# A change to a kernel

A Trainium2 kernel in raw Bass. Each change is traced through the code before it is run; then its result is given, and at the end why.

## The inputs

From the reference program:

~~~python
kernel_name = 'mk_adj_preln_d4_adj_r2_cad9c5'
~~~

The reference program's inputs, by name, type and shape:

~~~text
x: float32 [16, 512, 128]
adj: float32 [512, 512]
L0_gnn_W1: float32 [128, 128]
L0_gnn_b1: float32 [128]
L0_gnn_W2: float32 [128, 128]
L0_gnn_b2: float32 [128]
L1_gnn_Wg0: float32 [128, 128]
L1_gnn_bg0: float32 [128]
L1_gnn_Wg1: float32 [128, 128]
L1_gnn_bg1: float32 [128]
L1_gnn_Wih: float32 [4, 512, 128]
L1_gnn_Whh: float32 [4, 512, 128]
L1_gnn_bih: float32 [4, 512]
L1_gnn_bhh: float32 [4, 512]
L2_gnn_W1: float32 [256, 128]
L2_gnn_b1: float32 [256]
L2_gnn_g1: float32 [256]
L2_gnn_be1: float32 [256]
L2_gnn_W2: float32 [128, 256]
L2_gnn_b2: float32 [128]
L2_gnn_g2: float32 [128]
L2_gnn_be2: float32 [128]
L3_gnn_Wqkv: float32 [128, 384]
L3_gnn_Wo: float32 [128, 128]
~~~

## The kernel

This version passes the check below. Parts that the changes do not touch are left out, as marked.

~~~python
from contextlib import ExitStack, contextmanager
import concourse.bass as bass
from concourse import mybir
F32=mybir.dt.float32
BF16=mybir.dt.bfloat16
ALU=mybir.AluOpType
ACT=mybir.ActivationFunctionType
AX=mybir.AxisListType
P=128
N=512
NT=N//P
class Steps:
    def __init__(self, sem, base=0):
        self.sem, self.base, self.n = sem, base, 0
    def inc(self, ins):
        self.n += 1
        ins.then_inc(self.sem, 1)
# ... lines 18 to 21 left out
def constants(nc, sem, ident, ones, below, sub):
    filled=sem("filled"); shaped=sem("shaped")
    with nc.Block() as block:
        @block.gpsimd
        def _(pool):
# ... lines 27 to 31 left out
            nc.gpsimd.affine_select(out=sub[:],in_=sub[:],compare_op=ALU.is_equal,fill=0.0,base=-1,pattern=[[P,NT],[-1,N]],channel_multiplier=1).then_inc(shaped,1)
# ... lines 33 to 35 left out
        sb1=lambda n,s: c.enter_context(nc.sbuf_tensor(n,s,F32))
# ... lines 37 to 108 left out
PANEL=8
DELTA=1e-12
TINY=1e-30
def panel_block(p): return PANEL*p//P
def panel_lag(p): return (5,4,4,3)[panel_block(p)]
def update_from(p): return (1,1,2,2)[panel_block(p)]
def version(m):
    v=0
    while PANEL*(v+1)+panel_lag(v)<=m: v+=1
    return v
def slot(m):
    return PANEL-1-m%PANEL if m//PANEL%2==0 else PANEL+m%PANEL
def pending(m):
    s=[slot(q) for q in range(max(1,PANEL*version(m)),m)]
    return (min(s),max(s)+1) if s else None
def copies_of(v):
    return sum(NT-panel_block(p) for p in range(v))
def update_tile(m):
    p=m//PANEL-1
    if p<0: return None
    t=panel_block(p)+m%PANEL-update_from(p)
    return (p,t) if m%PANEL>=update_from(p) and t<NT else None
def ends_panel(m): return m>=PANEL and m%PANEL==0
def regime(m):
# ... lines 133 to 145 stand in the diff
    return (NT-1,copies_of(p)) if b+m%PANEL-update_from(p)<NT-1 else (b,copies_of(p)+1)
def tridiagonalise(nc, sem, psum, ident, ones, below, sub, A0, A1_, V, tau, esub):
    with ExitStack() as c:
# ... lines 149 to 155 stand in the diff
        gta=sb1("pairs_rows",[P,N]); gtb=sb1("pairs_rows_neg",[P,N])
        x_ready=sem("x_ready"); turned_ready=sem("pairs_turned_ready"); nrm_ready=sem("norm_part_ready"); gp_ready=sem("pair_parts_ready"); h_ready=sem("sign_ready"); sh_ready=sem("signed_unit_ready"); xm_ready=sem("x_below_ready"); u_ready=sem("beta_ready"); y_ready=sem("y_ready"); c_ready=sem("A_col_ready"); dp_ready=sem("dot_parts_ready"); kap_ready=sem("kappa_ready"); pc_ready=sem("p_col_ready"); w_ready=sem("w_ready"); ds=sem("dve_step"); e_ready=sem("unit_col_ready")
        xrow_ps=sem("xrow_ps"); s2_ps=sem("s2_ps"); sel_ps=sem("rows_ps"); g_ps=sem("pair_dots_ps"); Ax_ps=sem("Ax_ps"); r_ready=sem("inverse_norm_ready"); dot_ps=sem("u_dots_ps"); master=sem("A_in_psum"); gt_ps=sem("pairs_rows_ps"); up_ps=sem("A_updated_ps"); rest_ps=sem("rest_ps")
        root=sem("root"); t2_ready=sem("twice_norm_ready"); s_ready=sem("shift_ready"); ub_ready=sem("bu_ready"); ubh_ready=sem("half_bu_ready"); kept=sem("refl_kept"); gt_copied=sem("pairs_rows_copied"); A_copied=sem("A_copied"); squares=sem("rest_squares")
        MA=psum[0:4]; XR,GT=psum[4:6]
        LAST=N-1; PANELS=N//PANEL; TAIL=(NT-1)*P
        NORM=psum[6]; ROWS=psum[7][:,ROW0-2:ROW0+2+2*SLOTS]
        swapped=lambda a: a.rearrange("p (s e) -> p s e",e=2)[:,:,::-1]
        in_pairs=lambda a: a.rearrange("p (s e) -> p s e",e=2)
# ... lines 165 to 171 stand in the diff
        with nc.Block() as block:
            @block.tensor
            def _(pe):
                pe.wait_ge(x_ready,1)
                for t in range(NT):
                    nc.tensor.matmul(MA[t][:],ident[:],A0[:,t,:],start=True,stop=True).then_inc(master,1)
                def streamed(m, count):
                    t,copies=still_tile(m)
                    if count and copies: pe.wait_ge(A_copied,copies)
                    for _ in range(count):
                        nc.tensor.matmul(psum[t][:],still[:,0:P],still[:],start=False,stop=True,skip_group_check=True)
                def transposed(p):
                    pe.wait_ge(turned_ready,p+1)
                    if p<P//PANEL: pe.wait_ge(y_ready,PANEL*(p+1))
                    for t in range(panel_block(p),NT):
                        ins=nc.tensor.transpose(GT[0:32+SLOTS,t*P:(t+1)*P],turned[:,t,:],ident[:])
                    ins.then_inc(gt_ps,1)
                def updated(p, t):
                    c0=PANEL*p
                    pe.wait_ge(gt_copied,2*p+2)
                    pe.wait_ge(A_copied,copies_of(p))
                    nc.tensor.matmul(MA[t][:,c0:N],gta[:,t*P:(t+1)*P],gtb[:,c0:N],start=False,stop=True,skip_group_check=True).then_inc(up_ps,1)
                def pivot(m): return ident[:,m%P:m%P+1].broadcast_to([P,P])
                def row_selected(m, t):
# ... lines 196 to 218 stand in the diff
                    if r<3:
                        if r==2: product(m,NT-1)
                        else:
                            for t in range(b,NT):
# ... lines 223 to 237 stand in the diff
                        else:
                            pe.wait_ge(y_ready,m)
# ... lines 240 to 260 stand in the diff
                updated(p,NT-1)
                for t in range(NT):
                    pe.wait_ge(squares,t+1)
                    ins=nc.tensor.matmul(XR[:],ones[:],dsub[:,t,:],start=t==0,stop=t==NT-1)
                ins.then_inc(rest_ps,1)
            @block.scalar
            def _(act):
                def pairs_turned(p):
                    lo=G_+SLOTS*(p%2); sl=slice(panel_block(p),NT)
                    act.wait_ge(w_ready,PANEL*(p+1)-1); act.wait_ge(ub_ready,PANEL*(p+1)-1)
                    nc.scalar.copy(turned[:,sl,0:SLOTS],XG[:,sl,lo:lo+SLOTS])
                    nc.scalar.activation(turned[:,sl,32:32+SLOTS].rearrange("p t (s e) -> p t s e",e=2),XG[:,sl,lo:lo+SLOTS].rearrange("p t (s e) -> p t s e",e=2)[:,:,:,::-1],ACT.Copy,scale=-1.0).then_inc(turned_ready,1)
                def rows_copied(p):
                    c0=panel_block(p)*P
                    act.wait_ge(gt_ps,p+1)
                    nc.scalar.copy(gta[0:SLOTS,c0:N],GT[0:SLOTS,c0:N]).then_inc(gt_copied,1)
                    nc.scalar.copy(gtb[0:SLOTS,c0:N],GT[32:32+SLOTS,c0:N]).then_inc(gt_copied,1)
                def tile_copied(p, t):
                    c0=PANEL*(p-p%2)
                    act.wait_ge(up_ps,copies_of(p)+(t-panel_block(p)+1))
                    nc.scalar.copy(A[(p+1)%2][:,t,c0:N],MA[t][:,c0:N]).then_inc(A_copied,1)
                def reflector_kept(q):
                    nc.scalar.copy(tau[:,q-1:q],s[:,q%2,T0:T0+1]).then_inc(kept,1)
                    nc.scalar.copy(esub[:,q-1:q],s[:,q%2,S_:S_+1]).then_inc(kept,1)
                for m in range(1,N):
                    i=m-1; b=m//P; sl=slice(b,NT); u=m%2; U_=G_+2*slot(m); wide=b<NT-1; r=regime(m)
# ... lines 287 to 293 stand in the diff
                    ins=nc.scalar.activation(xm[:,b:b+1],XG[:,b,X_:X_+1],ACT.Copy,scale=below[:,b,i:i+1])
                    if wide: ins=nc.scalar.copy(xm[:,b+1:NT],XG[:,b+1:NT,X_])
                    ins.then_inc(xm_ready,1)
                    if r==0:
                        act.wait_ge(r_ready,m)
                        nc.scalar.activation(s[:,u,T2:T2+1],norm2(m),ACT.Identity,scale=s[:,u,R:R+1],bias=s[:,u,Y:Y+1]).then_inc(t2_ready,1)
# ... lines 300 to 312 stand in the diff
                        ins.then_inc(pc_ready,1)
                    act.wait_ge(u_ready,m)
# ... lines 315 to 321 stand in the diff
                act.wait_ge(A_copied,copies_of(PANELS)); act.wait_ge(kept,2*LAST)
            @block.vector
            def _(v):
                k=Steps(ds)
                def link(ins):
                    k.inc(ins); v.wait_ge(ds,k.at())
                k.inc(nc.vector.memset(XG[:],0.0)); k.inc(nc.vector.memset(tiny[:],TINY)); k.inc(nc.vector.memset(turned[:],0.0)); k.inc(nc.vector.memset(gp[:],0.0)); k.inc(nc.vector.memset(gta[:],0.0)); k.inc(nc.vector.memset(gtb[:],0.0)); k.inc(nc.vector.memset(still[:],0.0))
                for b_ in (V[:],tau[:,N-1:N],esub[:,N-1:N]): k.inc(nc.vector.memset(b_,0.0))
                link(nc.vector.tensor_scalar(dsub[:],sub[:],DELTA,None,ALU.mult))
                link(nc.vector.tensor_tensor(xt[:],sub[:,:,0],below[:,:,0],ALU.add))
                link(nc.vector.tensor_tensor(xt[:],A0[:,:,0],xt[:],ALU.mult))
                nc.vector.tensor_tensor(XG[:,:,X_],xt[:],dsub[:,:,0],ALU.add).then_inc(x_ready,1)
                v.wait_ge(x_ready,1)
                row_at=[0]
                def close(q):
                    w=q%2; sl=slice(q//P,NT); early=TAIL<=q+1<N
                    col=lambda j: s[:,w,j:j+1]
                    w_at=G_+2*slot(q)+1
                    v.wait_ge(ubh_ready,q); v.wait_ge(pc_ready,q)
                    if q==LAST: v.wait_ge(dot_ps,q)
                    nc.vector.scalar_tensor_tensor(out=col(KAP),in0=col(S_),scalar=dots(q)[:,1:2],in1=dots(q)[:,0:1],op0=ALU.mult,op1=ALU.add).then_inc(kap_ready,1)
                    v.wait_ge(kap_ready,q)
                    if early:
                        k.inc(nc.vector.tensor_scalar(col(KAPH),col(KAP),-0.5,None,ALU.mult)); half_at=k.at()
                        v.wait_ge(sel_ps,q+1)
                    nc.vector.scalar_tensor_tensor(out=XG[:,sl,w_at],in0=ubh[:,sl],scalar=col(KAP),in1=XG[:,sl,PC_],op0=ALU.mult,op1=ALU.add).then_inc(w_ready,1)
                    if early:
                        v.wait_ge(ds,half_at)
                        at=4+2*slot(q)
                        k.inc(nc.vector.scalar_tensor_tensor(out=ROWS[:,at:at+1],in0=col(KAPH),scalar=ROWS[:,at+1:at+2],in1=ROWS[:,3:4],op0=ALU.mult,op1=ALU.add)); row_at[0]=k.at()
                def step(m):
                    i=m-1; b=m//P; sl=slice(b,NT); NB=NT-b; u=m%2; a=A[version(m)%2]; L=pending(m); wide=b<NT-1; tiles=pe_tiles(m); r=regime(m)
                    col=lambda j: s[:,u,j:j+1]
                    x,y,cc=XG[:,sl,X_],XG[:,sl,Y_],XG[:,sl,C_]
                    ALPHA=ROWS[:,1:2] if wide else NORM[:,0:1]
                    n2=2*(L[1]-L[0]) if L else 0
                    own=[t for t in range(b,NT) if t not in tiles]
                    pairs=lambda: XG[:,sl,G_+2*L[0]:G_+2*L[1]]
                    longs=list(own) if wide else []
                    done={}
                    def mark(name, ins):
                        k.inc(ins); done[name]=k.at()
                    def after(name):
                        v.wait_ge(ds,done[name])
                    def multiply(count):
                        for _ in range(min(count,len(longs))):
                            t=longs.pop(0)
                            mark("Ax",nc.vector.tensor_tensor_reduce(out=junk[:,t,m:N],in0=XR[:,m:N],in1=a[:,t,m:N],scale=1.0,scalar=0.0,op0=ALU.mult,op1=ALU.add,accum_out=px[:,t:t+1]))
                    def pair_parts():
                        if not L: return
                        v.wait_ge(ub_ready,m-1); v.wait_ge(w_ready,m-1)
                        link(nc.vector.tensor_tensor(prod[:,sl,0:n2],pairs(),x.unsqueeze(2).broadcast_to([P,NB,n2]),ALU.mult))
                        nc.vector.tensor_reduce(gp[:,2+2*L[0]:2+2*L[1]],prod[:,sl,0:n2].rearrange("p t k -> p k t"),AX.X,ALU.add).then_inc(gp_ready,1)
                    def inverse():
                        v.wait_ge(root,m)
                        ins=nc.vector.reciprocal(col(R),col(Y))
                        if r==0: ins.then_inc(r_ready,1)
                        else: mark("R",ins)
                    def sign():
                        if wide: v.wait_ge(sel_ps,m)
                        if wide and L: v.wait_ge(g_ps,m-1)
                        nc.vector.tensor_scalar(col(H),ALPHA,0.0,0.5,ALU.is_ge,ALU.subtract).then_inc(h_ready,1)
                    def twice_norm():
                        after("R")
                        nc.vector.scalar_tensor_tensor(out=col(T2),in0=col(R),scalar=norm2(m),in1=col(Y),op0=ALU.mult,op1=ALU.add).then_inc(t2_ready,1)
                    def shift():
                        v.wait_ge(t2_ready,m); v.wait_ge(h_ready,m)
                        mark("S",nc.vector.tensor_tensor(col(S_),col(T2),col(H),ALU.mult))
                    def by_both():
                        if not L: return
                        v.wait_ge(g_ps,m-1)
                        both=psum[7][:,0:2*ROW0].rearrange("p (q c) -> p q c",c=ROW0)[:,:,2+2*L[0]:2+2*L[1]]
                        mark("cp",nc.vector.tensor_tensor(cprod[:,:,sl,0:n2],pairs().unsqueeze(1).broadcast_to([P,2,NB,n2]),both.unsqueeze(2).broadcast_to([P,2,NB,n2]),ALU.mult))
                    def by_dots():
                        v.wait_ge(g_ps,m-1)
                        mark("cp",nc.vector.tensor_tensor(cprod[:,0,sl,0:n2],pairs(),pair_dots(m)[:,2+2*L[0]:2+2*L[1]].unsqueeze(1).broadcast_to([P,NB,n2]),ALU.mult))
                    def by_rows():
                        if wide: v.wait_ge(sel_ps,m)
                        k.inc(nc.vector.tensor_tensor(cprod[:,1,sl,0:n2],pairs(),ROWS[:,4+2*L[0]:4+2*L[1]].unsqueeze(1).broadcast_to([P,NB,n2]),ALU.mult))
                    def corrections():
# ... lines 402 to 411 stand in the diff
                        k.inc(nc.vector.scalar_tensor_tensor(out=V[:,sl,i],in0=sub[:,sl,i],scalar=col(S_),in1=x,op0=ALU.mult,op1=ALU.add))
                    def less(out, in0, t, q):
                        if L: return nc.vector.tensor_tensor(out,in0,cor[:,q,t],ALU.subtract)
                        return nc.vector.tensor_copy(out,in0)
# ... lines 416 to 425 stand in the diff
                        v.wait_ge(y_ready,m)
                        k.inc(nc.vector.tensor_tensor_reduce(out=sq[:,0,sl],in0=V[:,sl,i],in1=y,scale=1.0,scalar=0.0,op0=ALU.mult,op1=ALU.add,accum_out=dp[:,0:1]))
                        nc.vector.tensor_tensor_reduce(out=sq[:,1,sl],in0=V[:,sl,i],in1=cc,scale=1.0,scalar=0.0,op0=ALU.mult,op1=ALU.add,accum_out=dp[:,1:2]).then_inc(dp_ready,1)
                    def denominator():
                        if r>0: after("S")
                        mark("N2",nc.vector.scalar_tensor_tensor(out=col(N2_),in0=col(S_),scalar=ALPHA,in1=col(S_),op0=ALU.add,op1=ALU.mult))
                    def inverses():
                        after("N2")
                        nc.vector.reciprocal(s[:,u,T0:T0+2],s[:,u,N2_:N2_+2]).then_inc(u_ready,1)
                    def p_column():
                        v.wait_ge(y_ready,m)
                        nc.vector.scalar_tensor_tensor(out=XG[:,sl,PC_],in0=cc,scalar=col(S_),in1=y,op0=ALU.mult,op1=ALU.add).then_inc(pc_ready,1)
                    def y_below():
                        v.wait_ge(y_ready,m)
                        mark("ym",nc.vector.tensor_tensor(ym[:,sl],y,below[:,sl,i],ALU.mult))
                    def x_by_shift():
                        v.wait_ge(xm_ready,m); v.wait_ge(u_ready,m)
                        mark("xq",nc.vector.tensor_tensor(xq[:,sl],xm[:,sl],col(Q).broadcast_to([P,NB]),ALU.mult))
                    def x_scaled():
                        after("xq")
                        mark("xt",nc.vector.tensor_tensor(xt[:,sl],xq[:,sl],col(T0).broadcast_to([P,NB]),ALU.mult))
                    def y_scaled():
# ... lines 448 to 472 stand in the diff
                    if m<LAST:
                        v.wait_ge(dot_ps,m); after("xt")
                        nc.vector.scalar_tensor_tensor(out=XG[:,sl,X_],in0=xt[:,sl],scalar=dots(m)[:,0:1],in1=yq[:,sl],op0=ALU.mult,op1=ALU.subtract).then_inc(x_ready,1)
                for m in range(1,N):
                    if m%64==0: v.wait_ge(ds,k.at()); v.sem_clear(ds); k.n=0
                    step(m)
                close(LAST)
                v.wait_ge(A_copied,copies_of(PANELS)); v.wait_ge(kept,2*LAST); v.wait_ge(ds,k.at())
                v.sem_clear(ds); k.n=0
                rest=junk[:,0]
                for t in range(NT):
                    link(nc.vector.tensor_tensor(dsub[:,t],below[:,t],V[:,t],ALU.mult))
                    nc.vector.tensor_tensor(dsub[:,t],dsub[:,t],dsub[:,t],ALU.mult).then_inc(squares,1)
                v.wait_ge(rest_ps,1)
# ... lines 487 to 493 left out
        sb1=lambda n,s: c.enter_context(nc.sbuf_tensor(n,s,F32))
# ... lines 495 to 538 left out
BLK=8
# ... lines 540 to 548 left out
def eigenvalues(nc, sem, psum, ident, neg_d, neg_e2, bound, k_index, lam, V, tau):
    with ExitStack() as c:
        sb1=lambda n,s: c.enter_context(nc.sbuf_tensor(n,s,F32))
# ... lines 552 to 560 left out
        BLOCKS=N//2//BLK
# ... lines 562 to 567 left out
        with nc.Block() as block:
# ... lines 569 to 574 left out
            def _(pe):
                def less_d(h):
                    xd=XD[h%4]
                    rows=neg_d[:].rearrange("p (a u) -> p a u",u=BLK)[:,h:2*BLOCKS-h:2*BLOCKS-1-2*h,:]
                    nc.tensor.matmul(xd.rearrange("p (d u) k -> p d u k",d=2),ident[:],rows.unsqueeze(3).broadcast_to([P,2,BLK,GRID]),start=True,stop=False)
                def plus_x(h):
                    nc.tensor.matmul(XD[h%4],ident[:],pts[:].unsqueeze(1).broadcast_to([P,2*BLK,GRID]),start=False,stop=True).then_inc(xd_ready,1)
# ... lines 582 to 608 left out
                def sweep(s):
# ... lines 610 to 614 left out
                    for h in range(BLOCKS):
# ... lines 616 to 618 left out
                        nc.tensor.matmul(PAIR[h%2][:],ident_b[:],sign[:,h%2,0:BLK*G2],start=False,stop=True).then_inc(paired,1)
# ... lines 620 to 636 left out
            def _(act):
                def factor(i):
                    act.wait_ge(factor_ps,i+1)
                    q,part=divmod(i-1,3)
                    if i==0:
                        nc.scalar.copy(tcol[:,0],F[:,0:NT]).then_inc(tcol_sb,1)
                        nc.scalar.activation(tcol[:,1],F[:,0:NT],ACT.Copy,scale=-1.0).then_inc(factor_sb,1)
# ... lines 644 to 656 left out
                def sweep(s):
# ... lines 658 to 661 left out
                    for h in range(BLOCKS):
                        act.wait_ge(ready,s*BLOCKS+(h+1))
                        if h>=2: act.wait_ge(paired,s*BLOCKS+(h-1))
                        nc.scalar.activation(sign[:,h%2],poly[:,h%2].rearrange("p u k -> p (u k)"),ACT.Sign,bias=bias[:,0:1]).then_inc(signed,1)
# ... lines 666 to 671 left out
                for g in range(NT-1):
                    if g: act.wait_ge(gsum,g)
                    nc.scalar.activation(kept_rows[:],crow[:],ACT.Sign,bias=k_half[:,g:g+1],scale=-1.0,accum_out=gacc[:,g:g+1]).then_inc(gsum,1)
# ... lines 675 to 905 left out
        sb1=lambda n,s: c.enter_context(nc.sbuf_tensor(n,s,F32))
# ... lines 907 to 1015 left out
def vectors_from_factors(nc, sem, psum, ident, d, e, lam, lane, cut, ecut, Z, Zt):
    with ExitStack() as c:
        sb1=lambda n,s: c.enter_context(nc.sbuf_tensor(n,s,F32))
# ... lines 1019 to 1022 left out
        step=sem("vec2_step"); io=sem("vec2_iota"); bc=sem("lam_bc"); sq=sem("norm2_ready"); rt=sem("norm_root"); zt_ready=sem("zt_ready"); zp=sem("z_ps"); hot_ready=sem("twist_ready"); hot_copied=sem("twist_copied"); swept=sem("lane_swept"); cut_swept=sem("cut_swept")
        sc=lambda j: s4[:,j,:]
        MN,MXP,NRM,Y,R,INV,ZL,RHO,VU,VAL,ACTV,REM,SGN,T0,T1=range(15)
        with nc.Block() as block:
# ... lines 1027 to 1040 left out
            def _(act):
# ... lines 1042 to 1050 left out
                act.wait_ge(sq,1)
# ... lines 1052 to 1058 left out
            def _(v):
# ... lines 1060 to 1112 left out
                nc.vector.tensor_reduce(sc(NRM),lane[0][:],AX.X,ALU.add).then_inc(sq,1)
                v.wait_ge(sq,1); v.wait_ge(rt,1)
# ... lines 1115 to 1158 left out
def back_transform(nc, sem, psum, ident, V, TT, U, UT, prm, w, raw):
    with ExitStack() as c:
        sb1=lambda n,s: c.enter_context(nc.sbuf_tensor(n,s,F32))
# ... lines 1162 to 1216 left out
def symmetric_eigenvectors(nc, sem, psum, ident, ones, prm, adj, adjT, deg, U, UT, wih, whh, keep, until_arranged):
    with ExitStack() as c:
# ... lines 1219 to 1221 left out
        A=UT; V=wih[:].rearrange("p g k -> p (g k)").rearrange("p (t n) -> p t n",n=N)
# ... lines 1223 to 1228 left out
        constants(nc,sem,ident,ones,below,sub)
        laplacian(nc,sem,psum,ident,prm["adj"],adj,adjT,deg,A)
        tridiagonalise(nc,sem,psum,ident,ones,below,sub,A,U,V,tau,esub)
# ... lines 1232 to 1234 left out
        diagonal_rows(nc,sem,psum,ident,A,esub,d,e,neg_d,neg_e2,bound,eigen_index)
        eigenvalues(nc,sem,psum,ident,neg_d,neg_e2,bound,eigen_index,lam,V,tau)
# ... lines 1237 to 1239 left out
        back_transform(nc,sem,psum,ident,V,tau,U,UT,prm,w,raw)
# ... lines 1241 to 1274 left out
def arrange_parameters(nc, sem, psum, ident, w, raw):
        rows,lw,w1,w2=raw["rows"],raw["lw"],raw["w1"],raw["w2"]
        tp=sem("param_ps"); ev=sem("param_done")
        with nc.Block() as block:
            @block.tensor
            def _(pe):
# ... lines 1281 to 1285 left out
                nc.tensor.transpose(psum[0][:,0:NROWS],rows[:],ident[0:NROWS,0:NROWS]).then_inc(tp,1)
# ... lines 1287 to 1307 left out
ROWS={"L1_gnn_bih":(0,16),"L1_gnn_bhh":(16,16),"L0_gnn_b1":(32,1),"L2_gnn_b1":(33,2),"L2_gnn_g1":(35,2),"L2_gnn_be1":(37,2),"L2_gnn_b2":(39,1),"L2_gnn_g2":(40,1),"L2_gnn_be2":(41,1),"L1_gnn_bg0":(42,1)}
NROWS=43
NLOADS=NT+len(ROWS)+4+6+2
def layernorm_relu(nc, sem, tag, X, H):
    with ExitStack() as c:
        sb1=lambda n,s: c.enter_context(nc.sbuf_tensor(n+tag,s,F32))
# ... lines 1314 to 1317 left out
        with nc.Block() as block:
            @block.vector
            def _(v):
# ... lines 1321 to 1354 left out
                nc.vector.tensor_scalar(H[:,t],H[:,t],0.0,None,ALU.max).then_inc(last,1)
                v.wait_ge(last,1)
            @block.scalar
            def _(act):
# ... lines 1359 to 1361 left out
                def normalise(t, lo, hi):
                    act.wait_ge(co,t+1)
                    for b in range(lo,hi):
                        nc.scalar.activation(H[:,t,b,:],X[:,t,b,:],ACT.Relu,bias=st[:,NB,t,b:b+1],scale=st[:,RS,t,b:b+1]).then_inc(ou,1)
# ... lines 1366 to 1372 left out
def graph_layers(nc, sem, psum, X, H, U, UT, adj, adjT, deg, w, ones, ident, AhT, bias1, HT):
# ... lines 1374 to 1377 left out
    with ExitStack() as c:
        sb1=lambda n,s: c.enter_context(nc.sbuf_tensor(n,s,F32))
# ... lines 1380 to 1384 left out
        hid_biased=sem("hid_biased"); stats=(sem("ln_stats_0"),sem("ln_stats_1")); step=sem("ln_step"); var_ready=(sem("ln_var_0"),sem("ln_var_1")); root=(sem("ln_root_0"),sem("ln_root_1")); coef=(sem("ln_coef_0"),sem("ln_coef_1")); h_ready=(sem("h_ready_0"),sem("h_ready_1"))
        gm=sem("gm_step"); rowsum_ready=sem("gm_rowsum_ready"); rowsum_ps=sem("gm_rowsum_ps"); bias_ready=sem("gm_bias_ready"); deg_ready=sem("gm_deg_ready"); deg_root=sem("gm_deg_root"); dis_ready=sem("gm_dis_ready"); dis_ps=sem("gm_dis_ps"); row_copied=sem("gm_row_copied")
        AGG,HID,OUT,Y=psum[0:2],psum[2:4],psum[4:6],psum[6:8]
        with nc.Block() as block:
            @block.tensor
            def _(pe):
                def layer(L, g, M1, Wa, Wb, finish):
                    g4=g*GROUP
                    for s,u in order(3):
                        b=g4+u
                        if s==0:
                            pe.wait_ge(h_ready[L],(b+1)*NT)
                            if b>=2: pe.wait_ge(agg_sb[L],b-1)
                            elif L==GC: pe.wait_ge(agg_sb[SP_],B)
# ... lines 1399 to 1401 left out
                        if s==1:
                            pe.wait_ge(agg_sb[L],b+1)
                            if b>=2: pe.wait_ge(hid_biased if L==GC else hid_sb[L],b-1)
                            elif L==GC: pe.wait_ge(hid_sb[SP_],B)
# ... lines 1406 to 1414 left out
                    for j in range(NT):
                        if g4+j>=2: pe.wait_ge(y_sb[L],g4+j-1)
                        elif L==GC: pe.wait_ge(y_sb[SP_],B)
# ... lines 1418 to 1438 left out
            def _(act):
# ... lines 1440 to 1442 left out
                def normalise(n, g, u):
                    if u==0: act.wait_ge(coef[n],g+1)
                    if n==1 and u==0: act.wait_ge(agg_ps[SP_],(g+1)*GROUP)
                    for t in range(NT):
                        nc.scalar.activation(H[:,t,g*GROUP+u,:],X[:,t,g*GROUP+u,:],ACT.Relu,bias=st[:,n,NB,t,u:u+1],scale=st[:,n,RS,t,u:u+1]).then_inc(h_ready[n],1)
                def aggregated(L, b):
# ... lines 1449 to 1451 left out
                    elif L==GC: act.wait_ge(hid_ps[SP_],B)
                    nc.scalar.copy(ag[:,u%2],AGG[u%2][:]).then_inc(agg_sb[L],1)
                def hidden(L, b):
                    u=b%GROUP
                    if b>=2: act.wait_ge(out_ps[L],b-1)
                    elif L==GC: act.wait_ge(out_ps[SP_],B)
# ... lines 1458 to 1490 left out
            def _(v):
# ... lines 1492 to 1498 left out
                def variance(n, g):
# ... lines 1500 to 1502 left out
                    if g: v.wait_ge(h_ready[n],g*GROUP*NT)
# ... lines 1504 to 1519 left out
                def second(L, b, b2):
# ... lines 1521 to 1523 left out
                    elif u==0 and L==GC: v.wait_ge(y_ps[SP_],B)
                    nc.vector.tensor_tensor(os[:,:,u,:],OUT[u%2][:].rearrange("p (t d) -> p t d",t=NT),b2[:].unsqueeze(1).broadcast_to([P,NT,D]),ALU.add).then_inc(out_sb[L],1)
# ... lines 1526 to 1580 left out
def recurrent_layer(nc, sem, psum, HT, WihT, WhhT, gate_bias):
    I,F_,G,O=range(4)
# ... lines 1583 to 1602 left out
    with ExitStack() as c:
        sb1=lambda n,s: c.enter_context(nc.sbuf_tensor(n,s,F32))
# ... lines 1605 to 1612 left out
        with nc.Block() as block:
# ... lines 1614 to 1623 left out
            def _(pe):
                for n,(p,j,s,u) in enumerate(steps):
                    if n>=2: pe.wait_ge(gates_sb,n-1)
                    if p>=SPREAD_FROM: pe.wait_ge(phased,by_phase.index((p,2*j+u,s))+1)
                    elif s==0 and outs_needed(p,2*j+u): pe.wait_ge(outd,outs_needed(p,2*j+u))
# ... lines 1629 to 1637 left out
            def _(act):
                def tail(n):
                    p,j,s,u=steps[n]; w=width(p)
                    act.wait_ge(cell,n+1)
                    nc.scalar.activation(th[:,u,0:w],C[:,u,0:w],ACT.Tanh,scale=0.5).then_inc(tc,1)
# ... lines 1643 to 1681 left out
def add_transposed(nc, sem, tag, psum, ident, HT, X, scale=None, bias=None):
    with ExitStack() as c:
        sb1=lambda n,s: c.enter_context(nc.sbuf_tensor(n+tag,s,F32))
        q=sb1("ht_in",[P,2,N])
        stg=sem("ht_staged"+tag); tp=sem("ht_ps"+tag); ad=sem("ht_added"+tag)
        with nc.Block() as block:
            @block.scalar
            def _(act):
                with act.Fori(0,B//2) as j:
                    for u in range(2):
                        act.wait_ge(tp,j*2)
                        src=HT[:,bass.ds(j*2+u,1),:].rearrange("p o n -> p (o n)")
                        if scale is None: nc.scalar.copy(q[:,u],src).then_inc(stg,1)
                        else: nc.scalar.activation(q[:,u],src,ACT.Identity,bias=bias,scale=scale).then_inc(stg,1)
# ... lines 1696 to 1711 left out
def batchnorm_layers(nc, sem, psum, ident, HT, H, HQ, AhT, W1T, W2T, cols, X):
    with ExitStack() as c:
        sb1=lambda n,s: c.enter_context(nc.sbuf_tensor(n,s,F32))
# ... lines 1715 to 1742 left out
        with ExitStack() as c2:
# ... lines 1744 to 1746 left out
            tps=sem("bn0_turned_ps"); added=sem("bn0_added"); stats=sem("bn0_ln_stats"); step=sem("bn0_ln_step"); var_ready=sem("bn0_ln_var"); root=sem("bn0_ln_root"); coef=sem("bn0_ln_coef"); h_ready=sem("bn0_h_ready")
# ... lines 1748 to 1752 left out
            with nc.Block() as block:
                @block.tensor
                def _(pe):
# ... lines 1756 to 1766 left out
                    for b in range(B):
                        pe.wait_ge(h_ready,(b+1)*NT)
# ... lines 1769 to 1776 left out
                def _(act):
# ... lines 1778 to 1780 left out
                    def normalise(b):
                        g,u=divmod(b,GROUP)
                        act.wait_ge(coef,g+1)
                        for t in range(NT):
                            nc.scalar.activation(H[:,t,b,:],X[:,t,b,:],ACT.Relu,bias=ls[:,g%2,NB,t,u:u+1],scale=ls[:,g%2,RS_,t,u:u+1]).then_inc(h_ready,1)
# ... lines 1786 to 1803 left out
                def _(v):
# ... lines 1805 to 1815 left out
                    def variance(g):
# ... lines 1817 to 1819 left out
                        if g>=2: v.wait_ge(h_ready,(g-1)*GROUP*NT)
# ... lines 1821 to 1851 left out
        with ExitStack() as c2:
            r=c2.enter_context(nc.sbuf_tensor("bn_relu",[P,2,2,N],F32))
            rel=sem("bn2_relu"); ops=sem("bn2_ps"); osb=sem("bn2_sb"); sts=sem("bn2_stats")
            with nc.Block() as block:
                @block.scalar
                def _(act):
                    for j in range(0,B//2):
                        for u in range(2):
                            act.wait_ge(ops,j*2)
                            for f in range(2):
                                nc.scalar.activation(r[:,u,f],Pm[f][:,j*2+u,:],ACT.Relu,bias=bia[:,f:f+1],scale=scl[:,f:f+1]).then_inc(rel,1)
# ... lines 1863 to 1871 left out
                def _(v):
                    for j in range(0,B//2):
                        for u in range(2):
                            v.wait_ge(ops,j*2+(u+1))
                            nc.vector.tensor_scalar(HQ[:,bass.ds(j*2+u,1),:].rearrange("p o n -> p (o n)"),psum[u][:],cols[:,39:40],None,ALU.add).then_inc(osb,1)
                        for u in range(2):
                            v.wait_ge(osb,j*2+(u+1))
                            nc.vector.bn_stats(st2[:,bass.ds(j*2+u,1),:].rearrange("p o n -> p (o n)"),HQ[:,bass.ds(j*2+u,1),:].rearrange("p o n -> p (o n)")).then_inc(sts,1)
                    v.wait_ge(sts,B)
        coefficients("2",2,3,[st2[:]])
        add_transposed(nc,sem,"_bn",psum,ident,HQ,X,scale=scl[:,2:3],bias=bia[:,2:3])
def attention(nc, sem, psum, ident, adj, H, Wqkv, Wo, X, out):
    with ExitStack() as c:
        sb1=lambda n,s: c.enter_context(nc.sbuf_tensor(n,s,F32))
# ... lines 1886 to 1889 left out
        S={n:sem("att_"+n) for n in names}
# ... lines 1891 to 1896 left out
        with nc.Block() as block:
# ... lines 1898 to 1901 left out
            def _(pe):
# ... lines 1903 to 1907 left out
                def project(b):
                    pe.wait_ge(S["hT_sb"],b+1)
                    nc.tensor.matmul(psum[1][:],Wqk[:],hT[:,b%2],start=True,stop=True).then_inc(S["g_ps"],1)
# ... lines 1911 to 1951 left out
            def _(act):
# ... lines 1953 to 1957 left out
                for n in range(TILES+2):
                    b,t=divmod(n,NT)
                    if n<TILES:
                        act.wait_ge(S["least"],n+1)
                        if n>=3: act.wait_ge(S["pT_ps"],n-2)
                        nc.scalar.activation(pr[:,n%3,0:w(t)],masked[:,n%3,0:w(t)],ACT.Exp,bias=least[:,b,t:t+1],scale=-1.0,accum_out=total[:,b,t:t+1]).then_inc(S["probs"],1)
# ... lines 1964 to 1970 left out
            def _(v):
                def projections(b):
                    v.wait_ge(S["g_ps"],b+1)
# ... lines 1974 to 2017 left out
def build(nc, args, out):
    with ExitStack() as c:
        sb=lambda n,s: c.enter_context(nc.sbuf_tensor(n,s,F32))
        psum=[c.enter_context(nc.psum_tensor(f"ps{i}",[P,512],F32)) for i in range(8)]
# ... lines 2022 to 2033 left out
        with ExitStack() as c2:
            HT=c2.enter_context(nc.sbuf_tensor("h_features",[P,B,N],F32))
            graph_layers(nc,sem,psum,X,H,U,UT,adj,adjT,deg,w,ones,ident,AhT,bias1,HT)
            recurrent_layer(nc,sem,psum,HT,w["WihT"],w["WhhT"],w["gate_bias"])
            parts.close(); sem=parts.enter_context(semaphores(nc))
            batchnorm_layers(nc,sem,psum,ident,HT,H,HTf,AhT,w["L2W1T"],w["L2W2T"],cols,X)
        layernorm_relu(nc,sem,"_3",X,H)
        attention(nc,sem,psum,ident,adj,H,w["L3_gnn_Wqkv"],w["L3_gnn_Wo"],X,out)
# ... lines 2042 to 2057 left out
~~~

## The check

Each version is built for the chip and then run in the instruction-level simulator with its race detector on. The run must end, and the outputs must be finite and agree with the reference within bounds. A version can fail by a data race, a semaphore race, a deadlock, NaN or inf, wrong values, a read of memory that it has not written, or a refusal by the build. The simulator fills memory that was never written with NaN and refuses most reads of bytes that still belong to an earlier tile. The race detector takes semaphore waits and drains, with what follows from them, as order. Queue order serves between TensorE's matmuls and transposes, except in the row-tile case below; on another engine it does not order a compute instruction's write after an earlier compute instruction's read, whatever the distance. It also counts as data races, when nothing orders them, two engines on one PSUM bank and 32-partition quadrant, reads included; two matmuls from different row tiles of one tiling mode into one bank and quadrant; and two Pool instructions in which different Q7 cores both read or both write the same 16 partitions, the cores being counted from each operand's start partition. A wait on an engine's compute instruction covers its earlier compute instructions. Most reads of SBUF or PSUM bytes last written under another tensor's name are refused, padding included.

## Change 1, to the kernel above

~~~diff
--- before.py
+++ after.py
@@ -133,13 +133,13 @@
     return min(m//P,3)
 def first_of_panel(m): return m>PANEL and m%PANEL==1
 def pe_tiles(m):
-    alone=regime(m)==3 or regime(m)<2 and (update_tile(m) or first_of_panel(m))
-    return range(NT-1 if alone else NT-2,NT)
+    return range(NT-1 if regime(m)==3 else NT-2,NT)
 def streams(m):
-    kind=3 if first_of_panel(m) else 2 if ends_panel(m) else 1 if update_tile(m) else 0
-    return (((0,1,2),(0,1,2),(0,1,2),(2,1,2)),((0,1,2),(0,1,2),(0,1,2),(2,1,2)),((0,2,2),(0,1,2),(0,2,2),(0,1,2)),((0,0,0),)*4)[regime(m)][kind]
+    if regime(m)==3: return (2 if update_tile(m) else 3,2)
+    return (1 if update_tile(m) or ends_panel(m) else 2,2)
 def still_tile(m):
     p=m//PANEL-1
+    if regime(m)==3: return (NT,0)
     if m>=2*P+PANEL: return (1,copies_of(2*P//PANEL))
     if p<0: return (NT-1,0)
     b=panel_block(p)
@@ -149,7 +149,7 @@
         sb1=lambda n,s: c.enter_context(nc.sbuf_tensor(n,s,F32))
         SLOTS=2*PANEL; Y_,C_,E_,X_,Z_,PC_,D_,G_=range(8); CW=G_+2*SLOTS; ROW0=64
         XG=sb1("vectors",[P,NT,CW]); prod=sb1("pair_products",[P,NT,2*SLOTS]); gp=sb1("norm_and_pair_parts",[P,2+2*SLOTS]); cprod=sb1("correction_products",[P,2,NT,2*SLOTS]); cor=sb1("correction",[P,2,NT])
-        sq=sb1("small_products",[P,3,NT]); dp=sb1("dot_parts",[P,2]); px=sb1("A_x_col",[P,NT]); xm=sb1("x_below",[P,NT]); ym=sb1("y_below",[P,NT]); xq=sb1("x_by_shift",[P,NT]); xt=sb1("x_scaled",[P,NT]); yq=sb1("y_scaled",[P,NT]); ubh=sb1("half_bu",[P,NT]); sh=sb1("signed_unit",[P,NT])
+        sq=sb1("small_products",[P,3,NT]); dp=sb1("dot_parts",[P,2]); px=sb1("A_x_col",[P,NT]); xm=sb1("x_below",[P,NT]); ym=sb1("y_below",[P,NT]); xq=sb1("x_by_shift",[P,NT]); xt=sb1("x_scaled",[P,NT]); yq=sb1("y_scaled",[P,NT]); ubh=sb1("half_bu",[P,NT]); sh=sb1("signed_unit",[P,1])
         junk=sb1("products",[P,NT,N]); s=sb1("refl",[P,2,10]); tiny=sb1("tiny",[P,1]); dsub=sb1("delta_sub",[P,NT,N])
         still=c.enter_context(nc.sbuf_tensor("zero_stream",[P,N],BF16))
         turned=sb1("pairs_and_turned",[P,NT,32+SLOTS])
@@ -165,7 +165,7 @@
         def pair_dots(m): return psum[(7,7,7,1)[regime(m)]][:,0:2+2*SLOTS]
         def dots(m): return NORM[:,2:4] if m<TAIL else psum[0][:,0:2]
         WIDE=P
-        def ax(m): return psum[0][:,2:3] if m>=TAIL else psum[5 if m<P+PANEL else 0][:,0:2*WIDE]
+        def ax(m): return psum[0][:,WIDE:2*WIDE] if m>=TAIL else psum[5 if m<P+PANEL else 0][:,0:2*WIDE]
         def norm2(m): return NORM[:,1:2] if m>=TAIL else NORM[:,0:1]
         A=(A0,A1_)
         Y,R,H,T2,N2_,S_,T0,Q,KAP,KAPH=range(10)
@@ -196,23 +196,27 @@
                     n=4+2*pending(m)[1] if pending(m) else 4
                     lo=PC_-X_ if m>=TAIL else 0
                     nc.tensor.matmul(in_pairs(ROWS[:,lo:n]),pivot(m),swapped(XG[:,t,X_+lo:X_+n]),start=True,stop=True).then_inc(sel_ps,1)
-                def product(m, j):
-                    b=m//P; tiles=pe_tiles(m)
-                    if j not in tiles: return
+                def product(m, j, rows=None):
+                    b=m//P; o=(j-pe_tiles(m)[0])*WIDE
                     pe.wait_ge(A_copied,copies_of(version(m)))
                     if PANEL<m<P+PANEL: pe.wait_ge(gt_copied,2*((m-1)//PANEL))
-                    w=WIDE if m<TAIL else 1; o=(j-tiles[0])*w
-                    for t in range(NT-1,b-1,-1):
-                        ins=nc.tensor.matmul(ax(m)[:,o:o+w],A[version(m)%2][:,t,j*P:(j+1)*P],XG[:,t,X_:X_+1].broadcast_to([P,w]),start=t==NT-1,stop=t==b)
-                    if j==tiles[0]: ins.then_inc(Ax_ps,1)
+                    for t in range(NT-1,b-1,-1) if rows is None else rows:
+                        ins=nc.tensor.matmul(ax(m)[:,o:o+WIDE],A[version(m)%2][:,t,j*P:(j+1)*P],XG[:,t,X_:X_+1].broadcast_to([P,WIDE]),start=t==NT-1,stop=t==b)
+                    if j==pe_tiles(m)[0] and t==b: ins.then_inc(Ax_ps,1)
                 def norm(m):
-                    pe.wait_ge(nrm_ready,m); pe.wait_ge(kap_ready,m-1)
+                    pe.wait_ge(nrm_ready,m)
+                    if m>1: pe.wait_ge(kap_ready,m-1)
                     nc.tensor.matmul(norm2(m),ones[:],gp[:,0:1],start=True,stop=True).then_inc(s2_ps,1)
                 def pair_sums(m):
                     L=pending(m)
                     if not L: return
                     pe.wait_ge(gp_ready,m-1)
                     nc.tensor.matmul(in_pairs(pair_dots(m)[:,2+2*L[0]:2+2*L[1]]),ones[:],swapped(gp[:,2+2*L[0]:2+2*L[1]]),start=True,stop=True).then_inc(g_ps,1)
+                def pair_products(m):
+                    L=pending(m); b=m//P
+                    for t in range(b,NT):
+                        ins=nc.tensor.matmul(in_pairs(pair_dots(m)[:,2+2*L[0]:2+2*L[1]]),XG[:,t,X_:X_+1].broadcast_to([P,P]),swapped(XG[:,t,G_+2*L[0]:G_+2*L[1]]),start=t==b,stop=t==NT-1)
+                    ins.then_inc(g_ps,1)
                 for m in range(1,N):
                     b=m//P; L=pending(m); tiles=pe_tiles(m); r=regime(m)
                     pe.wait_ge(x_ready,m)
@@ -223,15 +227,17 @@
                                 ins=nc.tensor.transpose(XR[:,t*P:(t+1)*P],XG[:,t,X_:X_+1].broadcast_to([P,P]),ident[:])
                             ins.then_inc(xrow_ps,1)
                         norm(m)
+                        if r==0: product(m,NT-1)
                         if m>1: pe.wait_ge(ub_ready,m-1); pe.wait_ge(w_ready,m-1)
+                        if r==2: pair_products(m)
                         row_selected(m,b)
-                        streamed(m,streams(m)[0])
-                        if r<2: product(m,NT-1)
-                        pair_sums(m)
+                        if r==0: pair_sums(m)
+                        if r==1:
+                            product(m,NT-1,range(NT-1,b,-1)); pair_sums(m); product(m,NT-1,range(b,b+1))
                         product(m,NT-2)
                         if ends_panel(m): transposed(m//PANEL-1)
                         if update_tile(m): updated(*update_tile(m))
-                        streamed(m,streams(m)[1])
+                        streamed(m,streams(m)[0])
                         if r<2:
                             pe.wait_ge(dp_ready,m)
                             nc.tensor.matmul(dots(m),ones[:],dp[:],start=True,stop=True).then_inc(dot_ps,1)
@@ -240,21 +246,22 @@
                             for t in range(b,NT):
                                 ins=nc.tensor.matmul(dots(m),V[:,t,m-1:m].broadcast_to([P,P]),XG[:,t,Y_:Y_+2],start=t==b,stop=t==NT-1)
                             ins.then_inc(dot_ps,1)
-                        streamed(m,streams(m)[2])
                     else:
-                        xx=XG[:,NT-1,X_:X_+1].broadcast_to([P,P])
-                        pe.wait_ge(e_ready,m-TAIL+1); pe.wait_ge(kap_ready,m-1)
-                        nc.tensor.matmul(NORM[:,0:2],xx,XG[:,NT-1,E_:X_+1],start=True,stop=True).then_inc(s2_ps,1)
+                        pe.wait_ge(e_ready,m-TAIL+1)
+                        if m==TAIL: pe.wait_ge(kap_ready,m-1)
+                        nc.tensor.matmul(NORM[:,0:2],XG[:,NT-1,X_:X_+1].broadcast_to([P,P]),XG[:,NT-1,E_:X_+1],start=True,stop=True).then_inc(s2_ps,1)
                         pe.wait_ge(ub_ready,m-1); pe.wait_ge(w_ready,m-1)
-                        nc.tensor.matmul(in_pairs(pair_dots(m)[:,2+2*L[0]:2+2*L[1]]),xx,swapped(XG[:,NT-1,G_+2*L[0]:G_+2*L[1]]),start=True,stop=True).then_inc(g_ps,1)
+                        pair_products(m)
                         product(m,NT-1)
                         if ends_panel(m): transposed(m//PANEL-1)
                         if update_tile(m): updated(*update_tile(m))
+                        streamed(m,streams(m)[0])
                         pe.wait_ge(y_ready,m)
                         nc.tensor.matmul(dots(m),V[:,NT-1,m-1:m].broadcast_to([P,P]),XG[:,NT-1,Y_:Y_+2],start=True,stop=True).then_inc(dot_ps,1)
                     if TAIL<=m+1<N:
                         pe.wait_ge(ub_ready,m); pe.wait_ge(pc_ready,m)
                         row_selected(m+1,NT-1)
+                    streamed(m,streams(m)[1])
                 p=PANELS-1
                 pe.wait_ge(w_ready,LAST); pe.wait_ge(ub_ready,LAST)
                 transposed(p)
@@ -287,7 +294,6 @@
                     act.wait_ge(x_ready,m)
                     if wide: nc.scalar.activation(sq[:,2,sl],XG[:,sl,X_],ACT.Square,accum_out=gp[:,0:1]).then_inc(nrm_ready,1)
                     if ends_panel(m): pairs_turned(m//PANEL-1)
-                    if first_of_panel(m) and r==0: rows_copied(m//PANEL-1)
                     act.wait_ge(s2_ps,m)
                     nc.scalar.activation(s[:,u,Y:Y+1],norm2(m),ACT.Sqrt,bias=tiny[:,0:1]).then_inc(root,1)
                     if TAIL<=m+1<N: nc.scalar.copy(XG[:,NT-1,E_:E_+1],ident[:,(m+1)%P:(m+1)%P+1]).then_inc(e_ready,1)
@@ -300,13 +306,8 @@
                     if r==0:
                         act.wait_ge(t2_ready,m); act.wait_ge(h_ready,m)
                         nc.scalar.activation(s[:,u,S_:S_+1],s[:,u,T2:T2+1],ACT.Copy,scale=s[:,u,H:H+1]).then_inc(s_ready,1)
-                    if r==2:
-                        act.wait_ge(h_ready,m)
-                        nc.scalar.activation(sh[:,sl],sub[:,sl,i],ACT.Copy,scale=s[:,u,H:H+1]).then_inc(sh_ready,1)
                     if m>1: reflector_kept(m-1)
-                    if first_of_panel(m) and P<=m<TAIL+PANEL: rows_copied(m//PANEL-1)
-                    if update_tile(m): tile_copied(*update_tile(m))
-                    if r>=2:
+                    if r==3:
                         act.wait_ge(y_ready,m)
                         for t in range(b,NT):
                             ins=nc.scalar.activation(XG[:,t,PC_:PC_+1],XG[:,t,C_:C_+1],ACT.Identity,scale=s[:,u,S_:S_+1],bias=XG[:,t,Y_:Y_+1])
@@ -315,7 +316,8 @@
                     if wide: nc.scalar.activation(XG[:,sl,U_],V[:,sl,i],ACT.Copy,scale=s[:,u,T0:T0+1]).then_inc(ub_ready,1)
                     act.wait_ge(ub_ready,m)
                     nc.scalar.activation(ubh[:,sl],XG[:,sl,U_],ACT.Copy,scale=-0.5).then_inc(ubh_ready,1)
-                    if m>TAIL and m%PANEL==0: rows_copied(m//PANEL-1)
+                    if update_tile(m): tile_copied(*update_tile(m))
+                    if ends_panel(m): rows_copied(m//PANEL-1)
                 reflector_kept(LAST)
                 p=PANELS-1
                 pairs_turned(p); rows_copied(p); tile_copied(p,NT-1)
@@ -402,10 +404,13 @@
                         if not L: return
                         after("cp")
                         mark("cor",nc.vector.tensor_reduce(cor[:,:,sl],cprod[:,:,sl,0:n2],AX.X,ALU.add))
+                    def signed_unit():
+                        v.wait_ge(h_ready,m)
+                        nc.vector.tensor_scalar(sh[:],sub[:,b,i:i+1],col(H),None,ALU.mult).then_inc(sh_ready,1)
                     def reflector():
-                        if r==2:
-                            v.wait_ge(sh_ready,m-2*P+1); v.wait_ge(t2_ready,m)
-                            k.inc(nc.vector.scalar_tensor_tensor(out=V[:,sl,i],in0=sh[:,sl],scalar=col(T2),in1=x,op0=ALU.mult,op1=ALU.add))
+                        if r==3:
+                            v.wait_ge(sh_ready,m-TAIL+1); v.wait_ge(t2_ready,m)
+                            k.inc(nc.vector.scalar_tensor_tensor(out=V[:,sl,i],in0=sh[:],scalar=col(T2),in1=x,op0=ALU.mult,op1=ALU.add))
                             return
                         if r==0: v.wait_ge(s_ready,m)
                         else: after("S")
@@ -416,10 +421,11 @@
                     def column_of_A():
                         if L: after("cor")
                         less(cc,a[:,sl,m],sl,1).then_inc(c_ready,1)
-                    def matrix_times_x():
-                        if wide and own:
+                    def first_rows_of_y():
+                        if own:
                             after("Ax")
                             k.inc(less(XG[:,b:tiles[0],Y_],px[:,b:tiles[0]],slice(b,tiles[0]),0))
+                    def last_rows_of_y():
                         v.wait_ge(Ax_ps,m)
                         less(XG[:,tiles[0]:NT,Y_],ax(m)[:,0:(len(tiles)-1)*WIDE+1:WIDE],slice(tiles[0],NT),0).then_inc(y_ready,1)
                     def dot_parts():
@@ -448,25 +454,22 @@
                         after("ym")
                         mark("yq",nc.vector.scalar_tensor_tensor(out=yq[:,sl],in0=ym[:,sl],scalar=col(Q),in1=dsub[:,sl,m],op0=ALU.mult,op1=ALU.subtract))
                     if m>1: close(m-1)
-                    if wide:
+                    if r<2:
                         pair_parts()
-                        v.wait_ge(A_copied,copies_of(version(m)))
-                        if r<2: v.wait_ge(xrow_ps,m)
-                        if r==0:
-                            multiply(1); inverse(); multiply(1); sign(); multiply(1)
-                            by_both(); corrections(); reflector(); column_of_A(); matrix_times_x(); denominator(); dot_parts(); inverses(); y_below(); p_column()
-                        elif r==1:
-                            multiply(1); inverse(); twice_norm(); multiply(1); sign(); shift(); by_both(); corrections()
-                            reflector(); column_of_A(); matrix_times_x(); denominator(); dot_parts(); inverses(); y_below(); p_column()
-                        else:
-                            inverse(); sign(); twice_norm(); by_both(); shift(); corrections(); reflector()
-                            column_of_A(); denominator(); matrix_times_x(); inverses(); y_below()
-                        x_by_shift(); y_scaled(); x_scaled()
+                        v.wait_ge(A_copied,copies_of(version(m))); v.wait_ge(xrow_ps,m)
+                    if r==0:
+                        multiply(1); inverse(); multiply(1); sign(); by_both(); corrections(); reflector(); column_of_A()
+                        first_rows_of_y(); denominator(); inverses(); x_by_shift(); x_scaled(); last_rows_of_y(); dot_parts(); y_below(); y_scaled(); p_column()
+                    elif r==1:
+                        multiply(1); inverse(); twice_norm(); by_both(); sign(); shift(); corrections(); reflector(); column_of_A()
+                        first_rows_of_y(); denominator(); inverses(); x_by_shift(); x_scaled(); last_rows_of_y(); dot_parts(); y_below(); y_scaled(); p_column()
+                    elif r==2:
+                        inverse(); twice_norm(); by_both(); sign(); shift(); corrections(); reflector(); v.wait_ge(A_copied,copies_of(version(m))); column_of_A()
+                        last_rows_of_y(); denominator(); inverses(); x_by_shift(); x_scaled(); y_below(); y_scaled(); p_column()
                     else:
                         v.wait_ge(ds,row_at[0])
-                        by_rows(); inverse(); sign(); twice_norm(); by_dots(); shift(); corrections()
-                        reflector(); denominator(); column_of_A(); matrix_times_x()
-                        inverses(); y_below()
+                        by_rows(); inverse(); sign(); twice_norm(); signed_unit(); by_dots(); reflector(); shift(); corrections()
+                        denominator(); column_of_A(); last_rows_of_y(); inverses(); y_below()
                         v.wait_ge(u_ready,m)
                         nc.vector.tensor_scalar(XG[:,sl,G_+2*slot(m)],V[:,sl,i],col(T0),None,ALU.mult).then_inc(ub_ready,1)
                         x_by_shift(); y_scaled(); x_scaled()
~~~

### Trace

1. The hunks in order.
 - `pe_tiles`: two TensorE tiles in regimes 0 to 2, one in regime 3. `streams` returns two counts. `still_tile` gives `(NT,0)` in regime 3.
 - `sh` shrinks to [P,1]. `ax(m)` in regime 3 becomes `psum[0][:,128:256]`.
 - TensorE: `product` takes `rows`, `norm` skips the `kap_ready` wait at m=1, and `pair_products` is new. The order of calls changes, and one of the two stream calls stands at the end of a step.
 - ScalarE: the early `rows_copied` calls and the `sh` activation go. `p_column` on ScalarE covers r==3 only. `tile_copied` and `rows_copied` move to the end of a step.
 - VectorE: `signed_unit` is new, `matrix_times_x` is split, and the sequences are rewritten.

2. Regimes: `regime` ends in `min(m//P,3)`, so r=0 is m 1..127, r=1 is 128..255, r=2 is 256..383, r=3 is 384..511. `TAIL`=384, and `wide` is b<3.

3. `still_tile` with `(NT,0)` would index `psum[4]` in `streamed`. psum[4] is XR, and in regime 3 `transposed` writes GT = psum[5]. XR carries the transposes of x only for r<2, and later `rest_ps` sums begin with start=True. The streamed matmul has start=False into psum[4]; `still` is zero, and only TensorE touches the bank. Finite, harmless. For m>=384, `copies`=0, so no wait is needed.

4. Streams in regimes 0 to 2 target `psum[t]` chosen by `still_tile`. Its lines for p>=0 partly show: for m>=264, bank 1 after `copies_of(32)`; p<0 gives bank 3. Bank 1 (matrix tile 1) is dead once panel 32 starts, since `panel_block(32)`=2. But `pair_dots` in regime 3 uses bank 1; r==3 streams now use bank 4. In r==2 `pair_dots` is bank 7, so from m=264 bank 1 has no reader. Can m=383's end stream clash with m=384? Both are TensorE; VectorE reads bank 1 only after `g_ps`, later in the queue.
 For 8<=m<264, `regime`'s last printed line gives `(NT-1,copies_of(p))` while m%8-update_from+b < 3, else `(b,copies_of(p)+1)`. Panel p's tile copies now occur at step end. Take m=9, p=0, b=0, update_from=1: t=0, condition 0<3, bank 3, wait `copies_of(0)`=0. Bank 3 is copied by ScalarE after update t=3, at m=12: there 0+4-1=3, not <3, so bank b=0 with wait `copies_of(0)+1`=1, the copy of tile 0 done at m=9. Safe. At m=8: condition 0-1<3, bank 3, copies_of(0).
 At m=16, p=1: bank 3 needs `copies_of(1)`=4, the last of which is the tile 3 copy at m=12's ScalarE end. Safe. But at m=11 the stream goes to bank 3 while ScalarE copies bank 2. At m=13..15, bank 0 is written while ScalarE last copied bank 0 at m=9, waited. Good.

5. Is the end stream at m=12 ahead of something it blocks? It waits A_copied>=1, met earlier. For p=1, bank 0 needs copies_of(1)+1. The copy is ScalarE at the end of the step that updates t=b. In block 2, update_from=2: for m=258 p=31 (block 1: 248//128=1), update_from(31)=1: t=1+m%8-1. m=257 t=1, 258 t=2, 259 t=3. m=259: 1+3-1=3, bank 1, wait copies_of(31)+1, done at m=257. Good.

6. Now the update chain. `updated(p,t)` waits `gt_copied>=2p+2`. `rows_copied(p)` now runs at the end of ScalarE's step m=8(p+1), after `ubh_ready`. `updated` first runs at m%8 = update_from, so m=9 or 8(p+1)+2: later than that step. `rows_copied` waits `gt_ps`, which `transposed` raises mid step m on TensorE, before the dot matmul. `transposed` waits `turned_ready`, raised by `pairs_turned` early in step m, whose waits are `w_ready` and `ub_ready` of 8(p+1)-1 = m-1. `close(m-1)` is first in VectorE's step m. No cycle. For regime 3 (m=384, 392...), ends_panel with `pairs_turned` before `s2_ps`: fine; `e_ready` of m comes in step m-1.

7. `transposed` in GT while `ax(m)` uses psum[5] for m<136: GT is psum[5]. At m=8, `product` writes psum[5][:,0:256] (start=True) and VectorE reads it in `last_rows_of_y` for y_ready m. `transposed(0)` waits `y_ready>=8*(p+1)`=8 =m before writing GT, for p<16. So VectorE's read of y at step 8 precedes. Does y at step 8 need anything behind `transposed` on TensorE? `Ax_ps` was issued before. `x` reads before y: sel, g, all earlier. `s2_ps` earlier. OK. The next `product` at m=9 has `gt_copied>=2*((9-1)//8)`=2: ScalarE has read GT. For m=8, PANEL<8 is false, fine. For m=16: 2*(15//8)=2; good. m=128: 2*15=30, m=129: 2*16=32. m=135: 32. At m=136 (p=16), ax moves to bank 0, and `transposed(16)` drops the y wait since p<16 fails. psum[5] was last read at step 135; `x_ready` m=136 covers it.
 Bank 0 as ax from m=136: tile 0 of the matrix is dead when b=1? panel 15 (columns 120..127, block 0) updates at m=129..132 with tile 0 copied at 129; MA[0] last copied by ScalarE at m=129. `still_tile` for p=15 at m=132..135 chooses b=0, bank 0, stream: before product at 136 in queue. For p=16, b=1: banks 1 or 3. Good.

8. r==3: `ax(m)` in psum[0][:,128:256], `dots(m)` psum[0][:,0:2], both bank 0. `product` starts at column 128; the start flag clears has_written bits only; dots are complete groups. A collision check: bank 0 TensorE product at m while VectorE reads dots(m-1)? `close(m-1)` reads dots(m-1) for kap, then `w_ready`; the product follows `w_ready>=m-1`, so ordered. VectorE x update reads dots before x_ready. dots(m) matmul is after `y_ready`, the ax read. `corrections` read bank 1 and 7.
 `row_selected(m+1,NT-1)` writes bank 7 after `ub_ready`,`pc_ready` of m. VectorE readers of ROWS at step m: `by_rows`, `ALPHA` is NORM since wide is false. The read by `by_rows` precedes ub_ready. `close(q)` early reads ROWS after `sel_ps`. Fine.
 NORM bank 6: `e_ready` wait then matmul into NORM[:,0:2] at m. The removed `kap_ready` wait for m>TAIL covered what? Readers of bank 6 at step m-1 (r=3): `norm2` by ScalarE (root) and VectorE `twice_norm`, and `ALPHA` in `sign` and `denominator`. `x_ready>=m` is waited at the step start, and it follows all VectorE instructions of step m-1 in the queue; a wait on it covers earlier ones. ScalarE's sqrt read NORM before `root`, which VectorE waited. dots(m-1) for m-1>=384 is bank 0. At m=384 the dots(383) in NORM are read by `close(383)`'s kap: that wait stays.

9. kap for `gp` etc. at r<3: NORM wait `kap_ready>=m-1` stays. At m=1 `kap_ready>=0` is trivial. 

10. `pair_products` in r==2: it writes psum[7][:,2+2L0..] with `g_ps`, after `w_ready`,`ub_ready`. It does not wait for `kap`, not needed. Readers of bank 7 at m-1: `by_both`, `sign`, `denominator`(ALPHA in ROWS), all before x_ready m. `close(m-1)` for q<383 reads no ROWS. But then `row_selected(m,b)` writes bank 7 while VectorE's `by_both` reads bank 7 after `g_ps` only. The question is whether `by_both` waits for `sel_ps`. In the new r==2 order `inverse(); twice_norm(); by_both(); sign()`, `by_both` waits only `g_ps,m-1`, and `pair_products` raises `g_ps` before `row_selected(m,b)` runs. The view `both` also covers the rows half at `ROW0`: `psum[7][:,0:128]` in two groups of 64, columns 2+2L0 onward, which is the ROWS pair section (ROW0-2+4). So it reads the selected rows without waiting for `sel_ps`.
 The old order had `sign()` first, with `sel_ps,m`, and TensorE's `pair_sums` after `row_selected`, so `g_ps` implied it. Unless left-out lines of `row_selected` (lines 193-195) matter: they cannot make VectorE wait.
 In r==0 and r==1, `row_selected` precedes `pair_sums`, so `g_ps` covers it: r==1's `by_both` before `sign` is safe.

11. Testing r==2 at m=257: b=2, L nonempty unless version covers: panel_lag(32)=4 and pending never empty for m>1 (s runs to m, version ≤ m minus lag). VectorE between `g_ps` and the read has `inverse` and `twice_norm` earlier, which wait `root`, from `s2_ps`, queued before pair_products. None gives `sel_ps`. Another path: `nrm`, `ub_ready`, `w_ready` are earlier. So the write by `row_selected` at bank 7 and VectorE's read are unordered: the same bytes and the same bank × quadrants. TensorE matmuls complete in order, so the wait on `g_ps` covers `pair_products` and what was issued before it, but not `row_selected`. First met at m=256, `sel_ps` count then 256 or so, unwaited until `sign`.

12. Remaining places: `signed_unit` writes `sh`, then `reflector` waits `sh_ready,m-383`, counts 1.. from m=384: right. `tensor_scalar` with [P,1] col is legal. `rows_copied` at m=504 then p=62 and the final p=63 after: counts fit.

13. Weighing: builds and regimes 0 and 1 look ordered. At m=256 the read of bank 7 in `by_both` has no edge from `row_selected`'s matmul. The detector works on order, not timing, so it should report on every schedule. The forecast is a data race.

Verdict before the run: it fails with a data race (chance of passing: 5 in 100).

### Result

The version failed with a data race.

~~~text
RaceCondition: Single-core race (core 0)
READ(y_scaled) without proper synchronization with prior op WRITE(y_scaled) which is DVE instruction #89, but this READ is only synchronized with DVE instructions through #88.
Prior Instruction I-21599 : DVE TensorScalarPtr wait:S[dve_step]>=22 out=[dt.float32@y_scaled_set:[[4, 128], [1, 4]]] in=[dt.float32@y_below_set:[[4, 128], [1, 4]], dt.float32@refl_set+17:[[20, 128], [1, 1]], dt.float32@delta_sub_set+1:[[2048, 128], [512, 4]]] op0=AluOpType.mult reverse0=False op1=AluOpType.subtract reverse1=False apply_transpose=False is_tensor_scalar_addr=False is_scalar_tensor_tensor=True is_tensor_tensor_scan=False negate_second_output=False  update:S[dve_step]++1
Current Instruction I-21604 : DVE TensorScalarPtr wait:S[dve_step]>=20 out=[dt.float32@vectors_set+3:[[156, 128], [39, 4]]] in=[dt.float32@x_scaled_set:[[4, 128], [1, 4]], dt.float32@ps6_set+2:[[512, 128], [1, 1]], dt.float32@y_scaled_set:[[4, 128], [1, 4]]] op0=AluOpType.mult reverse0=False op1=AluOpType.subtract reverse1=False apply_transpose=False is_tensor_scalar_addr=False is_scalar_tensor_tensor=True is_tensor_tensor_scan=False negate_second_output=False  update:S[x_ready]++1
~~~

## Trying a fix

The read is the last instruction of VectorE's `step`: it writes `XG[:,sl,X_]` from `xt`, `dots(m)` and `yq`, after `after("xt")`, here dve_step>=20. The prior write is `y_scaled()`, which waits for `ym` at 22, so `yq` counts as 23. The old sequences ended in `y_scaled(); x_scaled()`, so the count of `xt` covered `yq`. The change's lines for regimes 0 to 2 put `x_scaled()` before `last_rows_of_y()` and `y_scaled()`; only regime 3 keeps the old order. `dot_ps` rests on `dp_ready` or `y_ready`, both ahead of `yq`. The closing instruction must wait for both operands, which serves every regime and keeps the new order. Step 10 holds as a second fault: regime 2's `by_both()` needs `sel_ps`, which `sign()` placed before it supplies.

~~~diff
--- before.py
+++ after.py
@@ -465,5 +465,5 @@
                         first_rows_of_y(); denominator(); inverses(); x_by_shift(); x_scaled(); last_rows_of_y(); dot_parts(); y_below(); y_scaled(); p_column()
                     elif r==2:
-                        inverse(); twice_norm(); by_both(); sign(); shift(); corrections(); reflector(); v.wait_ge(A_copied,copies_of(version(m))); column_of_A()
+                        inverse(); twice_norm(); sign(); by_both(); shift(); corrections(); reflector(); v.wait_ge(A_copied,copies_of(version(m))); column_of_A()
                         last_rows_of_y(); denominator(); inverses(); x_by_shift(); x_scaled(); y_below(); y_scaled(); p_column()
                     else:
@@ -475,5 +475,5 @@
                         x_by_shift(); y_scaled(); x_scaled()
                     if m<LAST:
-                        v.wait_ge(dot_ps,m); after("xt")
+                        v.wait_ge(dot_ps,m); after("xt"); after("yq")
                         nc.vector.scalar_tensor_tensor(out=XG[:,sl,X_],in0=xt[:,sl],scalar=dots(m)[:,0:1],in1=yq[:,sl],op0=ALU.mult,op1=ALU.subtract).then_inc(x_ready,1)
                 for m in range(1,N):
~~~

The last instruction now waits for the counts of both `xt` and `yq`, whichever comes later, and both are raised earlier in the same step. In regime 2 `sign()` waits for `sel_ps` before bank 7 is read; TensorE raises it without needing anything later from VectorE, so no cycle arises. No count or space changes. The risk is another fault that the stop at step 1 hid, in moved copies, streams or left-out lines. Chance of passing: 82 in 100.

The patched version passed the check.

The run confirms that the patch cures the fault: the final update now waits for the `yq` count. No run tested the swap of `sign()` and `by_both()` alone, and nothing was run on a chip. The swap gives up the new place of `by_both()` in regime 2. One wait is redundant in each regime. "put `x_scaled()` before `last_rows_of_y()`" is false for regime 2, where `last_rows_of_y()` comes first.

## Why change 1 failed

The deciding rule, that VectorE queue order alone does not cover a read after a write, is in the message, and the Trainium skill's VectorE page agrees.

For a chip the matter is open: that page measured stale reads between consecutive ops and found one intervening DVE op removed them, and here `p_column()` intervenes. Not run on a chip.

The trace in hindsight. The outcome was reached by a wrong cause: steps 10 and 11 blamed `by_both` reading bank 7 without `sel_ps` in regime 2, while the run stopped at `m=1`. Step 13, "regimes 0 and 1 look ordered", is false: both lack the wait for `yq`, and so does regime 2. Step 8, "`corrections` read bank 1 and 7", is false: it reduces `cprod`; `by_dots` and `by_rows` read those banks. Step 4 credits "`regime`'s last printed line"; that return ends `still_tile`. Step 10 speaks of left-out lines of `row_selected`, "lines 193-195", but that function is printed in full, and so is `still_tile`, which step 4 says shows only partly. Step 1 passed over the swap of `y_scaled()` and `x_scaled()` as "rewritten". The second fault is supported by the code, though no run reported it: `g_ps` comes from `pair_products(m)`, ahead of `row_selected(m,b)`. The patched version lacks it, since `sign()`, with its wait for `sel_ps`, now precedes `by_both()` in regime 2.

To carry over. When a change reorders VectorE calls that share one step semaphore, recheck each wait that names only the formerly last producer: every operand of the reader needs a wait that covers its own writer, by that count or through another semaphore, or an explicit drain, because VectorE queue order alone does not order a read after a write.
